# A change to a kernel

A Trainium2 kernel in raw Bass. Each change is traced through the code before it is run; then its result is given, and at the end why.

## The inputs

The reference program's inputs, by name, type and shape:

~~~text
x: float32 [16, 256, 256]
ctx_1024: float32 [16, 77, 256]
L0_xattn_Wq: float32 [256, 256]
L0_xattn_bq: float32 [256]
L0_xattn_Wk: float32 [256, 256]
L0_xattn_bk: float32 [256]
L0_xattn_Wv: float32 [256, 256]
L0_xattn_bv: float32 [256]
L0_xattn_Wo: float32 [256, 256]
L0_xattn_bo: float32 [256]
L0_ffn_gate_w: float32 [8, 256]
L0_ffn_lb_bias: float32 [8]
L0_ffn_w1: float32 [8, 256, 256]
L0_ffn_w2: float32 [8, 256, 256]
L0_ffn_cfc: float32 [256, 256]
L0_ffn_cproj: float32 [256, 256]
~~~

## The kernel

This version passes the check below. Parts that the changes do not touch are left out, as marked.

~~~python
from contextlib import ExitStack
import concourse.bass as bass
import numpy as np
from concourse import mybir
F32 = mybir.dt.float32
BF16 = mybir.dt.bfloat16
I32 = mybir.dt.int32
U32 = mybir.dt.uint32
ALU = mybir.AluOpType
ACT = mybir.ActivationFunctionType
AX = mybir.AxisListType
P = 128
NK = 77
NH = 16
DH = 16
D = 256
KC = D // P
T = 2
TOK = T * P
E = 8
SW = 80
ROUNDS = 4
SPARE = 18
BANK = 512
SB = 3
ORDER = (8, 0, 1, 2, 3, 4, 5, 6, 7)
EXPERTS = E + 1
LN_EPS = 1e-5
class Signal:
    def __init__(self, sem, per):
        self.sem, self.per = sem, per
    def at(self, b, k=None):
        k = self.per if k is None else max(k, 0)
        value = (b + 1) * self.per + k
        return max(value, 0) if isinstance(value, int) else value
def xattn_moe_kernel(nc, x, ctx_in, wq, wk, wv, wo, bq, bk, bv, bo, gate_w, lb_bias, w1, w2, cfc, cproj,
                     ident_in, head_of_in, iota_in, keep_in, inv_k_in, out):
    NB = x.shape[0]
    sw_dram = nc.dram_tensor("sw_scratch", [E, TOK], F32, kind="Internal").ap()
    with ExitStack() as stack:
        def sb(name, shape, dt=F32):
            return stack.enter_context(nc.sbuf_tensor(name, shape, dt))
        def ps(name, shape):
            return stack.enter_context(nc.psum_tensor(name, shape, F32))
        signals = []
        def sig(name, per=1):
            signals.append(Signal(stack.enter_context(nc.semaphore(name)), per))
            return signals[-1]
        def plain(name):
            return stack.enter_context(nc.semaphore(name))
# ... lines 51 to 54 left out
        bq_sb, bk_sb = sb("bq_sb", [P, KC]), sb("bk_sb", [P, KC])
        bv_sb = sb("bv_sb", [NK, D])
        bo_sb = sb("bo_sb", [P, D])
        lb_sb = sb("lb_sb", [P, E])
        ident = sb("ident", [P, P])
        head_of = sb("head_of", [P, 8])
        iota = sb("iota", [P, E])
        keep = sb("keep", [P, NH * 8])
        inv_k = sb("inv_k", [P, NH * 8])
        ones = sb("ones", [P, 1])
        half_pow, neg_half_pow = sb("half_pow", [P, T * E]), sb("neg_half_pow", [P, T])
        x_sb = sb("x_sb", [P, 2, T, D])
        ctx_sb = sb("ctx_sb", [NK, D])
        ctxT = sb("ctxT", [P, KC, NK])
        kT = sb("kT", [P, KC, NK])
        k_diag = sb("k_diag", [P, KC, 8, NK])
        v_pad = sb("v_pad", [NK, 2, NH, 2 * DH])
        ln_stats, ln_mv, ln_rstd = sb("ln_stats", [P, T, 6]), sb("ln_mv", [P, T, 2]), sb("ln_rstd", [P, T])
        ln_veps = sb("ln_veps", [P, T])
        xn = sb("xn", [P, T, D])
        xnT = sb("xnT", [P, KC, TOK])
        qT = sb("qT", [P, KC, TOK])
        S = sb("S", [P, 2, T, NH, NK])
        top8 = sb("top8", [P, T, NH, 8])
        csum = sb("csum", [P, T, NH * 8])
        bounds = sb("bounds", [P, T, NH * 8])
        tau = sb("tau", [P, 2, T, NH])
        over = sb("over", [P, T, NH, NK])
        attn = sb("attn", [P, T, NH, NK])
        signs = sb("signs", [P, T, NH, SW], BF16)
        fold_a, fold_b = sb("fold_a", [P, T, NH, SW // 2], BF16), sb("fold_b", [P, T * NH, SW // 4], BF16)
        fsum, asum, den = (sb(n, [P, T * NH]) for n in ("fsum", "asum", "den"))
        rden, step = sb("rden", [P, T * NH]), sb("step", [P, T * NH])
        spare_f, spare_n, spare_r = (sb(f"spare_{n}", [P, T * NH]) for n in "fnr")
        tol, late, late_any = sb("tol", [P, T * NH]), sb("late", [P, T * NH]), sb("late_any", [P, 1])
        late_count = sb("late_count", [1, 1], I32)
        attnT = sb("attnT", [NK, T, NH, P])
        OT = sb("OT", [P, KC, TOK])
        xb = sb("xb", [P, 2, T, D])
# ... lines 94 to 127 left out
        logits_done, logits_sigm = sig("logits_done"), sig("logits_sigm")
        swT_done, swT_taken = sig("swT_done"), sig("swT_taken")
        k_diag_ready = sig("k_diag_ready")
        s_done, s_taken = sig("s_done", T), sig("s_taken", T)
# ... lines 132 to 134 left out
        tau_first, tau_ready = sig("tau_first", T), sig("tau_ready", ROUNDS)
        over_ready, relu_done, sign_done = (sig(n, ROUNDS * T) for n in ("over_ready", "relu_done", "sign_done"))
        f_summed, signs_folded = sig("f_summed", ROUNDS * T), sig("signs_folded", ROUNDS * T)
# ... lines 138 to 147 left out
        def x_loads(b):
            return 8 * b + 16
        def rt(r, t):
            return r * T + t + 1
        def row(ap, n):
            return ap.rearrange("(a n) -> a n", a=1).broadcast_to([n, ap.shape[0]])
        def chunked(w):
            return w.rearrange("(k p) n -> p k n", p=P)
# ... lines 156 to 160 left out
        N_ATT_LOADS = 4 + 10
        N_CONSTS = 7
        def turns(eng, turn, first=None):
            turn(0, 0, 1, new=True)
            if first is not None:
                first()
            turn(1, 1, 0, new=True, mid=True)
            turn(2, 0, 1, new=True, mid=True, late=True)
            with eng.Fori(3, NB - 1, 2) as b:
                turn(b, 1, 0, new=True, mid=True, late=True, old=True)
                turn(b + 1, 0, 1, new=True, mid=True, late=True, old=True)
            turn(NB - 1, 1, 0, new=True, mid=True, late=True, old=True)
            turn(NB, 0, 1, mid=True, late=True, old=True)
            turn(NB + 1, 1, 0, late=True, old=True)
            turn(NB + 2, 0, 1, old=True)
        @block.sync
        def _(sp):
            def load(b, p):
                sp.wait_ge(ctxT_done.sem, ctxT_done.at(b - 1))
                stand(sp)
                sp.dma_start(ctx_sb[:], ctx_in[b]).then_inc(ctx_loaded.sem, 16)
                sp.wait_ge(xn_ready.sem, xn_ready.at(b - 2))
                stand(sp)
                sp.wait_ge(xb_ready.sem, xb_ready.at(b - 2))
                stand(sp)
                sp.dma_start(x_sb[:, p], x[b].rearrange("(t p) d -> p t d", p=P)).then_inc(x_loaded[p], 16)
            def spread_weights(f, p):
                sp.wait_ge(swT_taken.sem, swT_taken.at(f))
                stand(sp)
                sp.dma_start(sw_dram[:], swT[:]).then_inc(sw_stored.sem, 16)
                sp.wait_ge(sw_stored.sem, sw_stored.at(f))
                stand(sp)
                sp.wait_ge(gated.sem, gated.at(f - 2))
                stand(sp)
                sp.dma_start(sw_all[:, p, 0:E, :],
                             sw_dram.rearrange("(a e) n -> a (e n)", a=1).broadcast_to([P, E * TOK])
                             ).then_inc(sw_spread.sem, 16)
            def store(f):
                sp.wait_ge(y_ready.sem, y_ready.at(f))
                stand(sp)
                sp.dma_start(out[f].rearrange("(t p) d -> p t d", p=P), y[:]).then_inc(out_stored.sem, 16)
            def turn(b, p, q, new=False, late=False, old=False):
                if new:
                    load(b + 1, q)
                if late:
                    spread_weights(b - 2, p)
                if old:
                    store(b - 3)
            sp.dma_start(ctx_sb[:], ctx_in[0]).then_inc(ctx_loaded.sem, 16)
            sp.dma_start(x_sb[:, 0], x[0].rearrange("(t p) d -> p t d", p=P)).then_inc(x_loaded[0], 16)
            for dst, src in ((wk_sb, wk), (wv_sb, wv), (wq_sb, wq), (wo_sb, wo)):
                sp.dma_start(dst[:], chunked(src)).then_inc(w_att, 16)
            turn(0, 0, 1, new=True)
            turn(1, 1, 0, new=True)
            turn(2, 0, 1, new=True, late=True)
            with sp.Fori(3, NB - 3, 2) as b:
                turn(b, 1, 0, new=True, late=True, old=True)
                turn(b + 1, 0, 1, new=True, late=True, old=True)
            for b in range(NB - 3, NB + 3):
                turn(b, b % 2, 1 - b % 2, new=b < NB - 1, late=b < NB + 2, old=True)
            sp.wait_ge(out_stored.sem, out_stored.at(NB - 1))
        @block.gpsimd
        def _(pool):
            for s in signals:
                pool.sem_inc(s.sem, s.per)
            pool.sem_inc(x_loaded[1], 8)
            for t, v in ((ones, 1.0), (half_pow, 0.5), (neg_half_pow, -0.5), (v_pad, 0.0),
                         (signs[:, :, :, NK:SW - 1], 26.0), (signs[:, :, :, SW - 1:], 25.0),
                         (sw_all[:, :, E, :], 1.0)):
                pool.memset(t[:], v).then_inc(consts, 1)
            pool.dma_start(w1_sb[:, 0:E], w1.rearrange("e (k p) n -> p e k n", p=P)).then_inc(w_ffn, 16)
            pool.dma_start(w1_sb[:, E], chunked(cfc)).then_inc(w_ffn, 16)
            pool.dma_start(w2_sb[:, 0:E], w2.rearrange("e (k p) n -> p e k n", p=P)).then_inc(w_ffn, 16)
            pool.dma_start(w2_sb[:, E], chunked(cproj)).then_inc(w_ffn, 16)
            pool.dma_start(gate_sb[:], chunked(gate_w)).then_inc(w_ffn, 16)
            pool.wait_ge(w_att, 16 * N_ATT_LOADS)
            pool.wait_ge(consts, N_CONSTS)
# ... lines 238 to 240 left out
            def new_keys(b):
                pool.wait_ge(k_taken.sem, k_taken.at(b))
                pool.wait_ge(s_done.sem, s_done.at(b - 1))
                pool.tensor_tensor(k_diag[:],
                                   kT[:].rearrange("p c (o k) -> p c o k", o=1).broadcast_to([P, KC, 8, NK]),
                                   head_of[:].rearrange("p (c h o) -> p c h o", c=1, o=1).broadcast_to([P, KC, 8, NK]),
                                   ALU.mult).then_inc(k_diag_ready.sem, 1)
            def new_residual(b, p):
                pool.wait_ge(x_loaded[p], x_loads(b))
                pool.wait_ge(x1_done.sem, x1_done.at(b - 2))
                pool.tensor_tensor(xb[:, p], x_sb[:, p],
                                   bo_sb[:].rearrange("p (o d) -> p o d", o=1).broadcast_to([P, T, D]),
                                   ALU.add).then_inc(xb_ready.sem, 1)
            def minus_tau(dst, p, t):
                return pool.tensor_tensor(dst, S[:, p, t],
                                          tau[:, p, t].rearrange("p (h o) -> p h o", o=1).broadcast_to([P, NH, NK]),
                                          ALU.subtract)
            def subtract(b, p, r, t):
                if r:
                    pool.wait_ge(tau_ready.sem, tau_ready.at(b, r))
                else:
                    pool.wait_ge(tau_first.sem, tau_first.at(b, t + 1))
                    pool.wait_ge(tau_ready.sem, tau_ready.at(b - 1))
                minus_tau(over[:, t], p, t).then_inc(over_ready.sem, 1)
            def mid_subtract(m, p, t):
                pool.wait_ge(tau_ready.sem, tau_ready.at(m))
                pool.wait_ge(aT_done.sem, aT_done.at(m - 1))
                minus_tau(attn[:, t], p, t).then_inc(attn_over.sem, 1)
            def late_rstd(m):
                pool.wait_ge(f_veps_ready.sem, f_veps_ready.at(m))
                pool.tensor_tensor(f_rstd[:], f_veps[:], neg_half_pow[:], ALU.pow).then_inc(f_rstd_ready.sem, 1)
            def late_weight_roots(m):
                pool.wait_ge(w_ready.sem, w_ready.at(m))
                pool.wait_ge(swT_done.sem, swT_done.at(m - 1))
                pool.tensor_tensor(sw[:].rearrange("p t e -> p (t e)"), wnorm[:].rearrange("p t e -> p (t e)"),
                                   half_pow[:], ALU.pow).then_inc(sw_ready.sem, 1)
            def turn(b, p, q, new=False, mid=False, late=False, old=False):
                if new:
                    new_rstd(b)
                    new_keys(b)
                if mid:
                    for t in range(T):
                        subtract(b - 1, q, 2, t)
                    for t in range(T):
                        subtract(b - 1, q, 3, t)
                if late:
                    late_rstd(b - 2)
                if new:
                    for t in range(T):
                        subtract(b, p, 0, t)
                if mid:
                    for t in range(T):
                        mid_subtract(b - 1, q, t)
                if late:
                    late_weight_roots(b - 2)
                if new:
                    new_residual(b, p)
                    for t in range(T):
                        subtract(b, p, 1, t)
            turns(pool, turn)
        @block.scalar
        def _(act):
            for dst, src in ((ident, ident_in), (head_of, head_of_in), (iota, iota_in), (keep, keep_in),
                             (inv_k, inv_k_in), (bq_sb, bq), (bk_sb, bk)):
                act.dma_start(dst[:], src).then_inc(w_att, 16)
            act.dma_start(bv_sb[:], row(bv, NK)).then_inc(w_att, 16)
            act.dma_start(bo_sb[:], row(bo, P)).then_inc(w_att, 16)
            act.dma_start(lb_sb[:], row(lb_bias, P)).then_inc(w_att, 16)
# ... lines 309 to 312 left out
            def new_context(b):
                act.wait_ge(ctxT_done.sem, ctxT_done.at(b))
                act.wait_ge(v_done.sem, v_done.at(b - 1))
                act.activation(ctxT[:], m_ps[:, 0, 0:KC * NK].rearrange("p (k n) -> p k n", k=KC),
                               ACT.Copy).then_inc(ctxT_taken.sem, 1)
            def new_keys(b):
                act.wait_ge(k_done.sem, k_done.at(b))
                act.wait_ge(k_diag_ready.sem, k_diag_ready.at(b - 1))
                for c in range(KC):
                    last = act.activation(kT[:, c], m_ps[:, 1, c * NK:(c + 1) * NK], ACT.Identity,
                                          bias=bk_sb[:, c:c + 1])
                last.then_inc(k_taken.sem, 1)
            def new_turned(b):
                act.wait_ge(q_done.sem, q_done.at(b - 1))
                for t in range(T):
                    act.wait_ge(xT_done.sem, xT_done.at(b, t + 1))
                    act.activation(xnT[:, :, t * P:(t + 1) * P], pair(1 - t), ACT.Copy).then_inc(xT_taken.sem, 1)
            def new_queries(b):
                act.wait_ge(s_done.sem, s_done.at(b - 1))
                for c in range(KC):
                    act.wait_ge(q_done.sem, q_done.at(b, c + 1))
                    act.activation(qT[:, c], m_ps[:, 1 - c, 0:TOK], ACT.Identity, bias=bq_sb[:, c:c + 1]
                                   ).then_inc(q_taken.sem, 1)
            def new_scores(b, p, t):
                act.wait_ge(s_done.sem, s_done.at(b, t + 1))
                act.wait_ge(attn_checked.sem, attn_checked.at(b - 2))
                flat = S[:, p, t].rearrange("p h k -> p (h k)")
                act.activation(flat[:, 0:12 * NK].rearrange("p (a n) -> p a n", a=2), s_ps[:, 0:2, 0:6 * NK],
                               ACT.Copy, scale=DH ** -0.5)
                act.activation(flat[:, 12 * NK:], s_ps[:, 2, 0:4 * NK], ACT.Copy, scale=DH ** -0.5
                               ).then_inc(s_taken.sem, 1)
            def sign_relu(b, r, t):
                act.wait_ge(over_ready.sem, over_ready.at(b, rt(r, t)))
                if r:
                    act.wait_ge(signs_folded.sem, signs_folded.at(b, rt(r - 1, t)))
                else:
                    act.wait_ge(signs_folded.sem, signs_folded.at(b - 1, rt(ROUNDS - 1, t)))
                act.activation(signs[:, t, :, 0:NK], over[:, t], ACT.Sign).then_inc(sign_done.sem, 1)
                act.wait_ge(sign_done.sem, sign_done.at(b, rt(r, t)))
                act.activation(over[:, t], over[:, t], ACT.Relu).then_inc(relu_done.sem, 1)
            def mid_attention(m, t):
                act.wait_ge(attn_over.sem, attn_over.at(m, t + 1))
                act.activation(attn[:, t], attn[:, t], ACT.Relu).then_inc(attn_ready.sem, 1)
            def late_product(m, t):
                for i in range(4):
                    n = 4 * t + i
                    act.wait_ge(aT_done.sem, aT_done.at(m, n + 1))
                    act.wait_ge(o_done.sem, o_done.at(m - 1, t + 1))
                    act.activation(attnT[:, t, 4 * i:4 * i + 4, :],
                                   s_ps[0:NK, n % SB, :].rearrange("p (h n) -> p h n", h=4),
                                   ACT.Copy).then_inc(aT_taken.sem, 1)
                act.wait_ge(o_done.sem, o_done.at(m, t + 1))
                act.wait_ge(wo_done.sem, wo_done.at(m - 1))
                act.activation(OT[:, :, t * P:(t + 1) * P], pair(t), ACT.Copy).then_inc(o_taken.sem, 1)
            def late_turned(m, p):
                act.wait_ge(l1_done.sem, l1_done.at(m - 2))
                for t in range(T):
                    act.wait_ge(x1T_done.sem, x1T_done.at(m, t + 1))
                    act.activation(x1nT[:, p, :, t * P:(t + 1) * P], pair(t), ACT.Copy).then_inc(x1T_taken.sem, 1)
            def late_sigmoids(m):
                act.wait_ge(logits_done.sem, logits_done.at(m))
                act.wait_ge(w_ready.sem, w_ready.at(m - 1))
                act.activation(sigm[:].rearrange("p t e -> p (t e)"), m_ps[:, 0, 0:T * E],
                               ACT.Sigmoid).then_inc(logits_sigm.sem, 1)
            def late_roots(f):
                act.wait_ge(swT_done.sem, swT_done.at(f))
                act.wait_ge(sw_stored.sem, sw_stored.at(f - 1))
                act.activation(swT[:], m_ps[0:E, 1, 0:TOK], ACT.Copy).then_inc(swT_taken.sem, 1)
            def old_square(f, i):
                act.wait_ge(gated.sem, gated.at(f, i + 1))
                act.wait_ge(l2_done.sem, l2_done.at(f, i - 1))
                act.activation(hid[:, i % 2], g[:, i % 2], ACT.Square).then_inc(hid_ready.sem, 1)
            def turn(b, p, q, new=False, mid=False, late=False, old=False):
                def square(i):
                    if old:
                        old_square(b - 3, i)
                if new:
                    new_context(b)
                if new:
                    new_keys(b)
                if mid:
                    sign_relu(b - 1, 1, 0)
                square(0)
                if mid:
                    sign_relu(b - 1, 1, 1)
                if new:
                    new_turned(b)
                    new_queries(b)
                square(1)
                if new:
                    new_scores(b, p, 0)
                if mid:
                    sign_relu(b - 1, 2, 0)
                square(2)
                if mid:
                    sign_relu(b - 1, 2, 1)
                if new:
                    new_scores(b, p, 1)
                if late:
                    late_product(b - 2, 0)
                square(3)
                if late:
                    late_product(b - 2, 1)
                square(4)
                if mid:
                    sign_relu(b - 1, 3, 0)
                square(5)
                if mid:
                    sign_relu(b - 1, 3, 1)
                if late:
                    late_turned(b - 2, p)
                square(6)
                if late:
                    late_sigmoids(b - 2)
                if new:
                    sign_relu(b, 0, 0)
                square(7)
                if new:
                    sign_relu(b, 0, 1)
                if mid:
                    mid_attention(b - 1, 0)
                square(8)
                if mid:
                    mid_attention(b - 1, 1)
                if late:
                    late_roots(b - 2)
            turns(act, turn)
        @block.tensor
        def _(pe):
            pe.wait_ge(w_att, 16 * N_ATT_LOADS)
            pe.wait_ge(consts, N_CONSTS)
            def late_roots(f):
                pe.wait_ge(sw_ready.sem, sw_ready.at(f))
                pe.wait_ge(x1T_taken.sem, x1T_taken.at(f, 2))
                for t in range(T):
                    last = pe.transpose(m_ps[0:E, 1, t * P:(t + 1) * P], sw[:, t, :], ident[:])
                last.then_inc(swT_done.sem, 1)
            def new_context(b):
                pe.wait_ge(ctx_loaded.sem, ctx_loaded.at(b))
                pe.wait_ge(gate_chain.sem, gate_chain.at(b - 3, 1))
                pe.wait_ge(v_taken.sem, v_taken.at(b - 1))
                for k in range(KC):
                    last = pe.transpose(m_ps[:, 0, k * NK:(k + 1) * NK], ctx_sb[:, k * P:(k + 1) * P],
                                        ident[0:NK, 0:NK])
                last.then_inc(ctxT_done.sem, 1)
            def new_keys(b):
                pe.wait_ge(ctxT_taken.sem, ctxT_taken.at(b))
                pe.wait_ge(late_taken.sem, late_taken.at(b - 2))
                for c in range(KC):
                    for k in range(KC):
                        last = pe.matmul(m_ps[:, 1, c * NK:(c + 1) * NK], wk_sb[:, k, c * P:(c + 1) * P],
                                         ctxT[:, k, :], start=(k == 0), stop=(k == KC - 1))
                last.then_inc(k_done.sem, 1)
            def new_values(b, late):
                pe.wait_ge(q_taken.sem, q_taken.at(b))
                if late:
                    pe.wait_ge(o_taken.sem, o_taken.at(b - 2, 1))
                for k in range(KC):
                    last = pe.matmul(m_ps[0:NK, 0, 0:D], ctxT[:, k, :], wv_sb[:, k, :],
                                     start=(k == 0), stop=(k == KC - 1))
                last.then_inc(v_done.sem, 1)
            def new_turned(b):
                pe.wait_ge(k_taken.sem, k_taken.at(b))
                for t in range(T):
                    pe.wait_ge(xn_ready.sem, xn_ready.at(b, t + 1))
                    for k in range(KC):
                        last = pe.transpose(m_ps[:, 1 - t, k * P:(k + 1) * P], xn[:, t, k * P:(k + 1) * P], ident[:])
                    last.then_inc(xT_done.sem, 1)
            def new_queries(b):
                pe.wait_ge(xT_taken.sem, xT_taken.at(b))
                for c in range(KC):
                    for k in range(KC):
                        last = pe.matmul(m_ps[:, 1 - c, 0:TOK], wq_sb[:, k, c * P:(c + 1) * P], xnT[:, k, :],
                                         start=(k == 0), stop=(k == KC - 1))
                    last.then_inc(q_done.sem, 1)
            def new_scores(b, t):
                pe.wait_ge(q_taken.sem, q_taken.at(b))
                pe.wait_ge(k_diag_ready.sem, k_diag_ready.at(b))
                if t:
                    pe.wait_ge(s_taken.sem, s_taken.at(b, t))
                else:
                    pe.wait_ge(aT_taken.sem, aT_taken.at(b - 3))
                for c, h0, n, bank, col in ((0, 0, 6, 0, 0), (0, 6, 2, 1, 0), (1, 0, 4, 1, 2), (1, 4, 4, 2, 0)):
                    last = pe.matmul(s_ps[:, bank, col * NK:(col + n) * NK], qT[:, c, t * P:(t + 1) * P],
                                     k_diag[:, c, h0:h0 + n, :].rearrange("p h k -> p (h k)"),
                                     start=True, stop=True)
                last.then_inc(s_done.sem, 1)
            def mid_unsettled(m, late):
                pe.wait_ge(late_known.sem, late_known.at(m))
                if late:
                    pe.wait_ge(swT_taken.sem, swT_taken.at(m - 1))
                pe.matmul(m_ps[0:1, 1, 0:1], late_any[:], ones[:], start=True, stop=True).then_inc(late_done.sem, 1)
            def late_product(m, p, t, new):
                pe.wait_ge(attn_checked.sem, attn_checked.at(m))
                if new:
                    pe.wait_ge(s_taken.sem, s_taken.at(m + 2))
                else:
                    pe.wait_ge(gate_chain.sem, gate_chain.at(m - 1, 1))
                for i in range(4):
                    n = 4 * t + i
                    pe.wait_ge(aT_taken.sem, aT_taken.at(m, n - SB + 1))
                    for j in range(4):
                        last = pe.transpose(s_ps[0:NK, n % SB, j * P:(j + 1) * P], attn[:, t, 4 * i + j, :], ident[:])
                    last.then_inc(aT_done.sem, 1)
                for i in range(4):
                    pe.wait_ge(aT_taken.sem, aT_taken.at(m, 4 * t + i + 1))
                    for j in (0, 2, 1, 3):
                        h = 4 * i + j
                        c, quad = h // 8, h % 8 // 2
                        last = pe.matmul(m_ps[32 * quad:32 * quad + 32, t, c * P:(c + 1) * P], v_pad[:, p, h, :],
                                         attnT[:, t, h, :], start=(h % 2 == 0), stop=(h % 2 == 1))
                last.then_inc(o_done.sem, 1)
# ... lines 525 to 533 left out
            def late_turned(m):
                for t in range(T):
                    pe.wait_ge(x1n_ready.sem, x1n_ready.at(m, t + 1))
                    for k in range(KC):
                        last = pe.transpose(m_ps[:, t, k * P:(k + 1) * P], x1n[:, t, k * P:(k + 1) * P], ident[:])
                    last.then_inc(x1T_done.sem, 1)
# ... lines 540 to 554 left out
            def layer2(f, i):
                e = ORDER[i]
                pe.wait_ge(hid_ready.sem, hid_ready.at(f, i + 1))
                if i == 0:
                    pe.wait_ge(y_ready.sem, y_ready.at(f - 1))
                for t in range(T):
                    for c in range(KC):
                        last = pe.matmul(y_ps[:, t, :], hid[:, i % 2, c, t * P:(t + 1) * P], w2_sb[:, e, c, :],
                                         start=(i == 0 and t == 0 and c == 0),
                                         stop=(i == EXPERTS - 1 and c == KC - 1), skip_group_check=True)
                last.then_inc(l2_done.sem, 1)
            def turn(b, p, q, new=False, mid=False, late=False, old=False):
                def l1(i):
                    if old:
                        layer1(b - 3, q, i)
                def l2(i):
                    if old:
                        layer2(b - 3, i)
                l1(0)
                if new:
                    new_context(b)
                l1(1)
                if new:
                    new_keys(b)
                    new_turned(b)
                l2(0)
                if new:
                    new_queries(b)
                l1(2)
                if new:
                    new_scores(b, 0)
                l2(1)
                l1(3)
                if new:
                    new_scores(b, 1)
                l2(2)
                l1(4)
                if late:
                    late_product(b - 2, p, 0, new)
                l2(3)
                if late:
                    late_product(b - 2, p, 1, new)
# ... lines 597 to 599 left out
                if late:
                    late_output(b - 2, new)
                l2(4)
                l1(6)
                l2(5)
                if late:
                    late_turned(b - 2)
                l1(7)
                if late:
                    late_route(b - 2, p)
                l2(6)
                l1(8)
                l2(7)
                if late:
                    late_roots(b - 2)
                if mid:
                    mid_unsettled(b - 1, late)
                l2(8)
            turns(pe, turn, lambda: pe.wait_ge(w_ffn, 16 * 5))
        @block.vector
        def _(dve):
            dve.wait_ge(w_att, 16 * N_ATT_LOADS)
            dve.wait_ge(consts, N_CONSTS)
            def norm_stats(b, t, src, stats, mv, veps, chain, ready):
                dve.bn_stats(stats[:, t], src).then_inc(chain.sem, 1)
                dve.wait_ge(chain.sem, chain.at(b, 2 * t + 1))
                stand(dve)
                dve.bn_aggr(mv[:, t], stats[:, t]).then_inc(chain.sem, 1)
                dve.wait_ge(chain.sem, chain.at(b, 2 * t + 2))
                dve.tensor_scalar(veps[:, t:t + 1], mv[:, t, 1:2], LN_EPS, None, ALU.add).then_inc(ready.sem, 1)
            def normalise(t, dst, src, mv, rstd, ready):
                dve.tensor_scalar(dst[:, t], src, mv[:, t, 0:1], rstd[:, t:t + 1],
                                  ALU.subtract, ALU.mult).then_inc(ready.sem, 1)
            def new_stats(b, p):
                dve.wait_ge(x_loaded[p], x_loads(b))
                for t in range(T):
                    norm_stats(b, t, x_sb[:, p, t], ln_stats, ln_mv, ln_veps, ln_chain, veps_ready)
            def new_norm(b, p):
                dve.wait_ge(rstd_ready.sem, rstd_ready.at(b))
                dve.wait_ge(xT_done.sem, xT_done.at(b - 1))
                for t in range(T):
                    normalise(t, xn, x_sb[:, p, t], ln_mv, ln_rstd, xn_ready)
            def new_values(b, p):
                dve.wait_ge(v_done.sem, v_done.at(b))
                dve.wait_ge(o_done.sem, o_done.at(b - 2))
                src = m_ps[0:NK, 0, 0:D].rearrange("p (a j d) -> p a j d", j=2, d=DH)
                bias = bv_sb[:].rearrange("p (a j d) -> p a j d", j=2, d=DH)
                for j in range(2):
                    dst = v_pad[:, p].rearrange("p (a j) d -> p a j d", j=2)[:, :, j, j * DH:(j + 1) * DH]
                    dve.tensor_tensor(dst, src[:, :, j, :], bias[:, :, j, :], ALU.add).then_inc(v_taken.sem, 1)
            def new_tau(b, p, t):
                dve.wait_ge(s_taken.sem, s_taken.at(b, t + 1))
                stand(dve)
                for h in range(NH):
                    last = dve.max(top8[:, t, h], S[:, p, t, h])
                last.then_inc(top_chain.sem, 1)
                dve.wait_ge(top_chain.sem, top_chain.at(b, 3 * t + 1))
                top = top8[:, t].rearrange("p h k -> p (h k)")
                dve.tensor_tensor_scan(csum[:, t], keep[:], top, 0.0, ALU.mult, ALU.add).then_inc(top_chain.sem, 1)
                dve.wait_ge(top_chain.sem, top_chain.at(b, 3 * t + 2))
                dve.scalar_tensor_tensor(bounds[:, t], csum[:, t], -1.0, inv_k[:], ALU.add, ALU.mult
                                         ).then_inc(top_chain.sem, 1)
                dve.wait_ge(top_chain.sem, top_chain.at(b, 3 * t + 3))
                dve.tensor_reduce(tau[:, p, t], bounds[:, t].rearrange("p (h k) -> p h k", k=8), AX.X, ALU.max
                                  ).then_inc(tau_first.sem, 1)
            def newton(b, p, r, between):
                n0 = 4 * r
                for t in range(T):
                    dve.wait_ge(sign_done.sem, sign_done.at(b, rt(r, t)))
                    dve.tensor_tensor(fold_a[:, t], signs[:, t, :, 0:SW // 2], signs[:, t, :, SW // 2:], ALU.add
                                      ).then_inc(signs_folded.sem, 1)
                    dve.wait_ge(relu_done.sem, relu_done.at(b, rt(r, t)))
                    dve.tensor_reduce(fsum[:, t * NH:(t + 1) * NH], over[:, t], AX.X, ALU.add
                                      ).then_inc(f_summed.sem, 1)
                dve.wait_ge(signs_folded.sem, signs_folded.at(b, rt(r, 1)))
                halves = fold_a[:].rearrange("p t h k -> p (t h) k")
                dve.tensor_tensor(fold_b[:], halves[:, :, 0:SW // 4], halves[:, :, SW // 4:], ALU.add
                                  ).then_inc(newton_chain.sem, 1)
                between()
                dve.wait_ge(newton_chain.sem, newton_chain.at(b, n0 + 1))
                dve.tensor_reduce(den[:], fold_b[:], AX.X, ALU.add).then_inc(newton_chain.sem, 1)
                dve.wait_ge(newton_chain.sem, newton_chain.at(b, n0 + 2))
                dve.reciprocal(rden[:], den[:]).then_inc(newton_chain.sem, 1)
                dve.wait_ge(newton_chain.sem, newton_chain.at(b, n0 + 3))
                dve.scalar_tensor_tensor(step[:], fsum[:], -1.0, rden[:], ALU.add, ALU.mult
                                         ).then_inc(newton_chain.sem, 1)
                dve.wait_ge(newton_chain.sem, newton_chain.at(b, n0 + 4))
                dve.scalar_tensor_tensor(flat(tau[:, p]), step[:], 2.0, flat(tau[:, p]), ALU.mult, ALU.add
                                         ).then_inc(tau_ready.sem, 1)
            def flat(ap):
                return ap.rearrange("p t h -> p (t h)")
            def mid_tolerance(m, p):
                tau_m = flat(tau[:, p])
                dve.wait_ge(tau_ready.sem, tau_ready.at(m))
                dve.scalar_tensor_tensor(tol[:], tau_m, -1.0, tau_m, ALU.mult, ALU.max).then_inc(late_chain.sem, 1)
                dve.wait_ge(late_chain.sem, late_chain.at(m, 1))
                dve.tensor_scalar(tol[:], tol[:], 1.0, 5e-7, ALU.max, ALU.mult).then_inc(late_chain.sem, 1)
                dve.wait_ge(late_chain.sem, late_chain.at(m, 2))
                dve.tensor_tensor(tol[:], tol[:], den[:], ALU.mult).then_inc(late_chain.sem, 1)
            def mid_check(m):
                for t in range(T):
                    dve.wait_ge(attn_ready.sem, attn_ready.at(m, t + 1))
                    dve.tensor_reduce(asum[:, t * NH:(t + 1) * NH], attn[:, t], AX.X, ALU.add
                                      ).then_inc(attn_summed.sem, 1)
                dve.wait_ge(late_chain.sem, late_chain.at(m, 3))
                dve.wait_ge(attn_summed.sem, attn_summed.at(m))
                dve.scalar_tensor_tensor(late[:], asum[:], -1.0, tol[:], ALU.add, ALU.is_gt
                                         ).then_inc(late_chain.sem, 1)
                dve.wait_ge(late_chain.sem, late_chain.at(m, 4))
                dve.tensor_reduce(late_any[:], late[:], AX.X, ALU.add).then_inc(late_known.sem, 1)
            def late_verdict(m):
                dve.wait_ge(late_done.sem, late_done.at(m))
                dve.tensor_copy(late_count[:], m_ps[0:1, 1, 0:1]).then_inc(late_taken.sem, 1)
            def late_settle(m, p):
                dve.wait_ge(late_taken.sem, late_taken.at(m))
                stand(dve)
                count = dve.value_load(late_count[0:1, 0:1], min_val=0, max_val=P * T * NH)
                with dve.If(count > 0):
                    spare_steps(p)
                dve.engine_nop().then_inc(attn_checked.sem, 1)
            def spare_steps(p):
# ... lines 721 to 723 left out
                K = 9
                with dve.Fori(0, SPARE) as s:
                    dve.tensor_tensor(all_r, all_s, tau_row, ALU.subtract).then_inc(spare_step, 1)
                    dve.wait_ge(spare_step, s * K + 1)
                    dve.tensor_scalar(all_r, all_r, 0.0, None, ALU.max).then_inc(spare_step, 1)
                    dve.wait_ge(spare_step, s * K + 2)
                    dve.tensor_reduce(spare_f[:], all_r, AX.X, ALU.add).then_inc(spare_step, 1)
                    dve.wait_ge(spare_step, s * K + 3)
                    dve.tensor_tensor(all_r, all_s, tau_row, ALU.is_gt).then_inc(spare_step, 1)
                    dve.wait_ge(spare_step, s * K + 4)
                    dve.tensor_reduce(spare_n[:], all_r, AX.X, ALU.add).then_inc(spare_step, 1)
                    dve.wait_ge(spare_step, s * K + 5)
                    dve.tensor_scalar(spare_n[:], spare_n[:], 1.0, None, ALU.max).then_inc(spare_step, 1)
# ... lines 737 to 741 left out
                    dve.wait_ge(spare_step, s * K + 8)
                    dve.tensor_tensor(tau_m, tau_m, spare_f[:], ALU.add).then_inc(spare_step, 1)
                    dve.wait_ge(spare_step, s * K + 9)
                    stand(dve)
                dve.tensor_tensor(all_r, all_s, tau_row, ALU.subtract).then_inc(spare_step, 1)
                dve.wait_ge(spare_step, SPARE * K + 1)
                dve.tensor_scalar(all_r, all_r, 0.0, None, ALU.max).then_inc(spare_step, 1)
                dve.wait_ge(spare_step, SPARE * K + 2)
                dve.sem_clear(spare_step)
            def late_stats(m, p):
                dve.wait_ge(xb_ready.sem, xb_ready.at(m))
                for t in range(T):
                    dve.wait_ge(wo_done.sem, wo_done.at(m, t + 1))
                    dve.tensor_tensor(x1[:, p, t], m_ps[:, t, 0:D], xb[:, p, t], ALU.add).then_inc(x1_done.sem, 1)
                for t in range(T):
                    dve.wait_ge(x1_done.sem, x1_done.at(m, t + 1))
                    norm_stats(m, t, x1[:, p, t], f_stats, f_mv, f_veps, f_chain, f_veps_ready)
            def late_norm(m, p):
                dve.wait_ge(f_rstd_ready.sem, f_rstd_ready.at(m))
                for t in range(T):
                    normalise(t, x1n, x1[:, p, t], f_mv, f_rstd, x1n_ready)
            def late_gate(m):
                dve.wait_ge(logits_sigm.sem, logits_sigm.at(m))
                dve.tensor_tensor(biased[:], m_ps[:, 0, 0:T * E].rearrange("p (t e) -> p t e", t=T),
                                  lb_sb[:].rearrange("p (o e) -> p o e", o=1).broadcast_to([P, T, E]),
                                  ALU.add).then_inc(gate_chain.sem, 1)
                dve.wait_ge(gate_chain.sem, gate_chain.at(m, 1))
                stand(dve)
# ... lines 770 to 784 left out
                for t in range(T):
                    last = dve.scalar_tensor_tensor(chosen[:, t], iota[:], best_f[:, t, 1:2], first[:, t],
                                                    ALU.is_equal, ALU.add)
                last.then_inc(gate_chain.sem, 1)
                dve.wait_ge(gate_chain.sem, gate_chain.at(m, 6))
                dve.tensor_tensor(wsel[:], sigm[:], chosen[:], ALU.mult).then_inc(gate_chain.sem, 1)
                dve.wait_ge(gate_chain.sem, gate_chain.at(m, 7))
                dve.tensor_reduce(wsum[:], wsel[:], AX.X, ALU.add).then_inc(gate_chain.sem, 1)
                dve.wait_ge(gate_chain.sem, gate_chain.at(m, 8))
                dve.tensor_scalar(wsum[:], wsum[:], 1e-6, None, ALU.add).then_inc(gate_chain.sem, 1)
                dve.wait_ge(gate_chain.sem, gate_chain.at(m, 9))
                dve.reciprocal(wrec[:], wsum[:]).then_inc(gate_chain.sem, 1)
# ... lines 797 to 801 left out
            def old_gates(f, p, i):
                e = ORDER[i]
                if i == 1:
                    dve.wait_ge(sw_spread.sem, sw_spread.at(f))
                dve.wait_ge(l1_done.sem, l1_done.at(f, i + 1))
                dve.wait_ge(hid_ready.sem, hid_ready.at(f, i - 1))
                dve.scalar_tensor_tensor(g[:, i % 2], h_ps[:, i % 2], 0.0,
                                         sw_all[:, p, e:e + 1, :].broadcast_to([P, KC, TOK]),
                                         ALU.max, ALU.mult).then_inc(gated.sem, 1)
            def old_finish(f, p):
                dve.wait_ge(l2_done.sem, l2_done.at(f))
                dve.wait_ge(out_stored.sem, out_stored.at(f - 1))
                for t in range(T):
                    dve.tensor_tensor(y[:, t], y_ps[:, t, :], x1[:, p, t], ALU.add).then_inc(y_ready.sem, 1)
            def turn(b, p, q, new=False, mid=False, late=False, old=False):
                def gates(i):
                    if old:
                        old_gates(b - 3, q, i)
                if late:
                    late_verdict(b - 2)
                if new:
                    new_stats(b, p)
                if late:
                    late_settle(b - 2, p)
                gates(0)
                if new:
                    new_norm(b, p)
                if mid:
                    newton(b - 1, q, 1, lambda: gates(1))
                else:
                    gates(1)
                gates(2)
                if new:
                    new_tau(b, p, 0)
                if mid:
                    newton(b - 1, q, 2, lambda: gates(3))
                else:
                    gates(3)
                if new:
                    new_tau(b, p, 1)
                gates(4)
                if new:
                    new_values(b, p)
                if late:
                    late_stats(b - 2, p)
                gates(5)
                if late:
                    late_norm(b - 2, p)
                if mid:
                    newton(b - 1, q, 3, lambda: gates(6))
                    mid_tolerance(b - 1, q)
                else:
                    gates(6)
                if late:
                    late_gate(b - 2)
                gates(7)
                if new:
                    newton(b, p, 0, lambda: gates(8))
                else:
                    gates(8)
                if mid:
                    mid_check(b - 1)
                if old:
                    old_finish(b - 3, q)
            turns(dve, turn)
def kernel(**inputs):
    import concourse.bacc as bacc
    from concourse.bass_utils import run_bass_kernel_spmd
    a = {k.replace("L0_xattn_", "").replace("L0_ffn_", ""): np.ascontiguousarray(v) for k, v in inputs.items()}
    def turned(w):
        return np.ascontiguousarray(np.swapaxes(w, -1, -2))
    arrays = {
# ... lines 874 to 879 left out
        "iota": np.tile(np.arange(E, dtype=np.float32), (P, 1)),
        "keep": np.tile(np.array([0] + [1] * 7, np.float32), (P, NH)),
        "inv_k": np.tile((1.0 / np.arange(1, 9)).astype(np.float32), (P, NH)),
    }
    nc = bacc.Bacc("TRN2", target_bir_lowering=False, num_devices=1)
    args = [nc.dram_tensor(f"in_{n}", v.shape, mybir.dt.from_np(v.dtype), kind="ExternalInput").ap()
            for n, v in arrays.items()]
    out = nc.dram_tensor("out_y", a["x"].shape, F32, kind="ExternalOutput").ap()
# ... lines 888 to 891 left out
~~~

## The check

Each version is built for the chip and then run in the instruction-level simulator with its race detector on. The run must end, and the outputs must be finite and agree with the reference within bounds. A version can fail by a data race, a semaphore race, a deadlock, NaN or inf, wrong values, a read of memory that it has not written, or a refusal by the build. The simulator fills memory that was never written with NaN and refuses most reads of bytes that still belong to an earlier tile.

## Change 1, to the kernel above

~~~diff
--- before.py
+++ after.py
@@ -79,9 +79,9 @@
         csum = sb("csum", [P, T, NH * 8])
         bounds = sb("bounds", [P, T, NH * 8])
         tau = sb("tau", [P, 2, T, NH])
-        over = sb("over", [P, T, NH, NK])
+        over = sb("over", [P, 2, T, NH, NK])
         attn = sb("attn", [P, T, NH, NK])
-        signs = sb("signs", [P, T, NH, SW], BF16)
+        signs = sb("signs", [P, 2, T, NH, SW], BF16)
         fold_a, fold_b = sb("fold_a", [P, T, NH, SW // 2], BF16), sb("fold_b", [P, T * NH, SW // 4], BF16)
         fsum, asum, den = (sb(n, [P, T * NH]) for n in ("fsum", "asum", "den"))
         rden, step = sb("rden", [P, T * NH]), sb("step", [P, T * NH])
@@ -225,7 +225,7 @@
                 pool.sem_inc(s.sem, s.per)
             pool.sem_inc(x_loaded[1], 8)
             for t, v in ((ones, 1.0), (half_pow, 0.5), (neg_half_pow, -0.5), (v_pad, 0.0),
-                         (signs[:, :, :, NK:SW - 1], 26.0), (signs[:, :, :, SW - 1:], 25.0),
+                         (signs[:, :, :, :, NK:SW - 1], 26.0), (signs[:, :, :, :, SW - 1:], 25.0),
                          (sw_all[:, :, E, :], 1.0)):
                 pool.memset(t[:], v).then_inc(consts, 1)
             pool.dma_start(w1_sb[:, 0:E], w1.rearrange("e (k p) n -> p e k n", p=P)).then_inc(w_ffn, 16)
@@ -260,8 +260,8 @@
                     pool.wait_ge(tau_ready.sem, tau_ready.at(b, r))
                 else:
                     pool.wait_ge(tau_first.sem, tau_first.at(b, t + 1))
-                    pool.wait_ge(tau_ready.sem, tau_ready.at(b - 1))
-                minus_tau(over[:, t], p, t).then_inc(over_ready.sem, 1)
+                    pool.wait_ge(tau_ready.sem, tau_ready.at(b - 2))
+                minus_tau(over[:, p, t], p, t).then_inc(over_ready.sem, 1)
             def mid_subtract(m, p, t):
                 pool.wait_ge(tau_ready.sem, tau_ready.at(m))
                 pool.wait_ge(aT_done.sem, aT_done.at(m - 1))
@@ -280,23 +280,24 @@
                     new_keys(b)
                 if mid:
                     for t in range(T):
-                        subtract(b - 1, q, 2, t)
-                    for t in range(T):
                         subtract(b - 1, q, 3, t)
-                if late:
-                    late_rstd(b - 2)
                 if new:
                     for t in range(T):
                         subtract(b, p, 0, t)
+                if late:
+                    late_rstd(b - 2)
                 if mid:
                     for t in range(T):
                         mid_subtract(b - 1, q, t)
+                if new:
+                    for t in range(T):
+                        subtract(b, p, 1, t)
                 if late:
                     late_weight_roots(b - 2)
                 if new:
                     new_residual(b, p)
                     for t in range(T):
-                        subtract(b, p, 1, t)
+                        subtract(b, p, 2, t)
             turns(pool, turn)
         @block.scalar
         def _(act):
@@ -341,15 +342,15 @@
                                ACT.Copy, scale=DH ** -0.5)
                 act.activation(flat[:, 12 * NK:], s_ps[:, 2, 0:4 * NK], ACT.Copy, scale=DH ** -0.5
                                ).then_inc(s_taken.sem, 1)
-            def sign_relu(b, r, t):
+            def sign_relu(b, p, r, t):
                 act.wait_ge(over_ready.sem, over_ready.at(b, rt(r, t)))
                 if r:
                     act.wait_ge(signs_folded.sem, signs_folded.at(b, rt(r - 1, t)))
                 else:
-                    act.wait_ge(signs_folded.sem, signs_folded.at(b - 1, rt(ROUNDS - 1, t)))
-                act.activation(signs[:, t, :, 0:NK], over[:, t], ACT.Sign).then_inc(sign_done.sem, 1)
+                    act.wait_ge(signs_folded.sem, signs_folded.at(b - 2))
+                act.activation(signs[:, p, t, :, 0:NK], over[:, p, t], ACT.Sign).then_inc(sign_done.sem, 1)
                 act.wait_ge(sign_done.sem, sign_done.at(b, rt(r, t)))
-                act.activation(over[:, t], over[:, t], ACT.Relu).then_inc(relu_done.sem, 1)
+                act.activation(over[:, p, t], over[:, p, t], ACT.Relu).then_inc(relu_done.sem, 1)
             def mid_attention(m, t):
                 act.wait_ge(attn_over.sem, attn_over.at(m, t + 1))
                 act.activation(attn[:, t], attn[:, t], ACT.Relu).then_inc(attn_ready.sem, 1)
@@ -388,13 +389,12 @@
                         old_square(b - 3, i)
                 if new:
                     new_context(b)
-                if new:
                     new_keys(b)
                 if mid:
-                    sign_relu(b - 1, 1, 0)
+                    sign_relu(b - 1, q, 2, 0)
                 square(0)
                 if mid:
-                    sign_relu(b - 1, 1, 1)
+                    sign_relu(b - 1, q, 2, 1)
                 if new:
                     new_turned(b)
                     new_queries(b)
@@ -402,38 +402,38 @@
                 if new:
                     new_scores(b, p, 0)
                 if mid:
-                    sign_relu(b - 1, 2, 0)
+                    sign_relu(b - 1, q, 3, 0)
                 square(2)
-                if mid:
-                    sign_relu(b - 1, 2, 1)
                 if new:
                     new_scores(b, p, 1)
+                if mid:
+                    sign_relu(b - 1, q, 3, 1)
+                square(3)
                 if late:
                     late_product(b - 2, 0)
-                square(3)
+                square(4)
                 if late:
                     late_product(b - 2, 1)
-                square(4)
-                if mid:
-                    sign_relu(b - 1, 3, 0)
+                if new:
+                    sign_relu(b, p, 0, 0)
                 square(5)
-                if mid:
-                    sign_relu(b - 1, 3, 1)
+                if new:
+                    sign_relu(b, p, 0, 1)
                 if late:
                     late_turned(b - 2, p)
+                if mid:
+                    mid_attention(b - 1, 0)
                 square(6)
+                if mid:
+                    mid_attention(b - 1, 1)
                 if late:
                     late_sigmoids(b - 2)
-                if new:
-                    sign_relu(b, 0, 0)
                 square(7)
                 if new:
-                    sign_relu(b, 0, 1)
-                if mid:
-                    mid_attention(b - 1, 0)
+                    sign_relu(b, p, 1, 0)
                 square(8)
-                if mid:
-                    mid_attention(b - 1, 1)
+                if new:
+                    sign_relu(b, p, 1, 1)
                 if late:
                     late_roots(b - 2)
             turns(act, turn)
@@ -497,10 +497,9 @@
                                      k_diag[:, c, h0:h0 + n, :].rearrange("p h k -> p (h k)"),
                                      start=True, stop=True)
                 last.then_inc(s_done.sem, 1)
-            def mid_unsettled(m, late):
+            def late_unsettled(m):
                 pe.wait_ge(late_known.sem, late_known.at(m))
-                if late:
-                    pe.wait_ge(swT_taken.sem, swT_taken.at(m - 1))
+                pe.wait_ge(swT_taken.sem, swT_taken.at(m - 1))
                 pe.matmul(m_ps[0:1, 1, 0:1], late_any[:], ones[:], start=True, stop=True).then_inc(late_done.sem, 1)
             def late_product(m, p, t, new):
                 pe.wait_ge(attn_checked.sem, attn_checked.at(m))
@@ -571,6 +570,8 @@
                     if old:
                         layer2(b - 3, i)
                 l1(0)
+                if late:
+                    late_unsettled(b - 2)
                 if new:
                     new_context(b)
                 l1(1)
@@ -610,11 +611,9 @@
                 l2(6)
                 l1(8)
                 l2(7)
+                l2(8)
                 if late:
                     late_roots(b - 2)
-                if mid:
-                    mid_unsettled(b - 1, late)
-                l2(8)
             turns(pe, turn, lambda: pe.wait_ge(w_ffn, 16 * 5))
         @block.vector
         def _(dve):
@@ -666,10 +665,10 @@
                 n0 = 4 * r
                 for t in range(T):
                     dve.wait_ge(sign_done.sem, sign_done.at(b, rt(r, t)))
-                    dve.tensor_tensor(fold_a[:, t], signs[:, t, :, 0:SW // 2], signs[:, t, :, SW // 2:], ALU.add
+                    dve.tensor_tensor(fold_a[:, t], signs[:, p, t, :, 0:SW // 2], signs[:, p, t, :, SW // 2:], ALU.add
                                       ).then_inc(signs_folded.sem, 1)
                     dve.wait_ge(relu_done.sem, relu_done.at(b, rt(r, t)))
-                    dve.tensor_reduce(fsum[:, t * NH:(t + 1) * NH], over[:, t], AX.X, ALU.add
+                    dve.tensor_reduce(fsum[:, t * NH:(t + 1) * NH], over[:, p, t], AX.X, ALU.add
                                       ).then_inc(f_summed.sem, 1)
                 dve.wait_ge(signs_folded.sem, signs_folded.at(b, rt(r, 1)))
                 halves = fold_a[:].rearrange("p t h k -> p (t h) k")
@@ -817,29 +816,30 @@
                 def gates(i):
                     if old:
                         old_gates(b - 3, q, i)
+                if new:
+                    new_stats(b, p)
+                gates(0)
                 if late:
                     late_verdict(b - 2)
                 if new:
-                    new_stats(b, p)
+                    new_norm(b, p)
                 if late:
                     late_settle(b - 2, p)
-                gates(0)
-                if new:
-                    new_norm(b, p)
-                if mid:
-                    newton(b - 1, q, 1, lambda: gates(1))
+                if mid:
+                    newton(b - 1, q, 2, lambda: gates(1))
                 else:
                     gates(1)
                 gates(2)
                 if new:
                     new_tau(b, p, 0)
-                if mid:
-                    newton(b - 1, q, 2, lambda: gates(3))
+                gates(3)
+                if new:
+                    new_tau(b, p, 1)
+                if mid:
+                    newton(b - 1, q, 3, lambda: gates(4))
+                    mid_tolerance(b - 1, q)
                 else:
-                    gates(3)
-                if new:
-                    new_tau(b, p, 1)
-                gates(4)
+                    gates(4)
                 if new:
                     new_values(b, p)
                 if late:
@@ -847,20 +847,19 @@
                 gates(5)
                 if late:
                     late_norm(b - 2, p)
-                if mid:
-                    newton(b - 1, q, 3, lambda: gates(6))
-                    mid_tolerance(b - 1, q)
+                if new:
+                    newton(b, p, 0, lambda: gates(6))
                 else:
                     gates(6)
+                if mid:
+                    mid_check(b - 1)
+                gates(7)
                 if late:
                     late_gate(b - 2)
-                gates(7)
-                if new:
-                    newton(b, p, 0, lambda: gates(8))
+                if new:
+                    newton(b, p, 1, lambda: gates(8))
                 else:
                     gates(8)
-                if mid:
-                    mid_check(b - 1)
                 if old:
                     old_finish(b - 3, q)
             turns(dve, turn)
~~~

### Trace

**Step 1. The hunks in order.**
- Allocations: `over` becomes `[P, 2, T, NH, NK]` and `signs` becomes `[P, 2, T, NH, SW]`.
- Pool constants: the two `signs` memsets gain an index. There are still 7 increments of `consts`.
- `subtract`: round 0 waits `tau_ready.at(b - 2)` instead of `b - 1`, and it writes `over[:, p, t]`.
- Pool `turn`: now (b-1, round 3), (b, 0), `late_rstd`, `mid_subtract`, (b, 1), `late_weight_roots`, `new_residual`, (b, 2).
- `sign_relu`: takes `p`, and round 0 waits `signs_folded.at(b - 2)`.
- Scalar `turn`: the rounds are moved among the `square(i)` calls, and `mid_attention` comes earlier.
- Tensor: `mid_unsettled` becomes `late_unsettled(b - 2)` after `l1(0)` (bank 1 of `m_ps`, `late_done`). `l2(8)` goes before `late_roots`.
- `newton`: reads `signs[:, p, t]` and `over[:, p, t]`.
- Vector `turn`: `late_verdict`, `late_settle`, the newton rounds, `mid_check` and `late_gate` are moved.

**Step 2. Space and operands.** `over` grows by 2·16·77·4 = 9856 bytes per partition and `signs` by 2·16·80·2 = 5120, together 14976. The total cannot be formed, because declarations are left out. The memset slice `signs[:, :, :, :, NK:SW - 1]` has free dimensions 2, 2, 16, 2, and the outer three step evenly by 80, so four free pairs suffice. The pads of both halves are written before the first fold, since Vector waits `consts` for 7. Nothing is refused on the printed lines.

**Step 3. Can Pool overwrite `over` while batch b-2 is still reading it?** `over[:, p]` was last used by batch b-2. `tau_ready.at(b - 2)` stands for its fourth tau update. That update follows both fsum reductions, and each reduction waited `relu_done`. For b=0 the value is max(-4+4, 0) = 0, and nothing has used the slot. For `signs`, `signs_folded.at(b - 2)` covers all eight folds of b-2. The slot reuse is closed by these two waits.

**Step 4. Do the shared counters keep their order across batches?** In turn b Pool increments `over_ready` for (b-1, 3), (b, 0), (b, 1), (b, 2). Scalar does the signs for (b-1, 2), (b-1, 3), (b, 0), (b, 1), and Vector runs newton in that same order. Every batch finishes its four rounds before the next batch adds its own first count, so `at(b, rt(r, t))` names the right increment.

**Step 5. The moved verdict matmul on bank 1.** `late_unsettled(m)` waits `late_known.at(m)`, which comes from `mid_check` in turn m+1, and `swT_taken.at(m - 1)`, the last reader of bank 1 in that turn. The next writer is `new_keys`, which waits `late_taken.at(b - 2)`, so the Vector read is finished. With no `new`, `late_product` is next on that bank and waits `attn_checked`, which follows `late_taken`. Could Vector block before the verdict? It runs `new_stats` and `gates(0)`, which needs only `l1(0)`, and `l1(0)` precedes `late_unsettled`. No cycle arises here.

**Step 6. Each `newton` has a gate inside it; does Scalar supply both of its signs before it needs that gate?** `newton` first loops over both t with `dve.wait_ge(sign_done.sem, sign_done.at(b, rt(r, t)))`, then issues `fold_b`, and only then calls `between()`. On Scalar, `old_square(f, i)` begins with `act.wait_ge(gated.sem, gated.at(f, i + 1))`, so square i needs gate i. Both signs of a round must therefore stand before the square of the gate inside it.
- newton(b-1, 2) holds gates(1). `sign_relu(b - 1, q, 2, 1)` comes before `square(1)`. Good.
- newton(b-1, 3) holds gates(4). `sign_relu(b - 1, q, 3, 1)` comes before `square(3)`. Good.
- newton(b, 0) holds gates(6). `sign_relu(b, p, 0, 1)` comes after `square(5)` and before `square(6)`. Good.
- newton(b, 1) holds gates(8). Scalar's tail reads `square(7)`, `sign_relu(b, p, 1, 0)`, `square(8)`, `sign_relu(b, p, 1, 1)`. The second sign stands after the square that needs gate 8.

**Step 7. That last case by hand.** Turns 0 to 2 have no `old`, so `square` and `gates` do nothing, and the signs of round 1 reach Vector. Turn 3 has `new` and `old` both, with b=3 and f=0.
- Vector enters `newton(3, 1, 1, lambda: gates(8))`. For t=0 it waits `sign_done` at (3+1)·8 + rt(1,0) = 32+3 = 35. Scalar supplies this after `square(7)`.
- For t=1 it waits `sign_done` at 32+4 = 36. Only the Sign activation of `sign_relu(3, 1, 1, 1)` makes the count 36.
- Scalar is at `square(8)`, which is `old_square(0, 8)`, and waits `gated.at(0, 9)`. The declaration of `gated` is left out. Its increments are one per `old_gates` call, nine per batch, with per = 9 the value is 9+9 = 18, and the ninth comes from gates(8).
- gates(8) is the `between()` of the very newton that is waiting for 36.

Could anything else make either count? `gated` is incremented only in `old_gates` among the printed lines, and `sign_done` only in `sign_relu`. After the initial preset neither has another source. Could Scalar go round its own wait? Its queue is strict FIFO according to the Trainium skill's TensorE page, so the later Sign cannot pass the waiting Square. The wait is a cycle between Vector and Scalar.

**Step 8. Did the old order avoid this?** There gates(8) sat in `newton(b, p, 0, ...)`, and `sign_relu(b, 0, 1)` stood before `square(8)`. The removed order was what broke the cycle, so the count in step 7 is consistent with the passing code.

**Step 9. Is turn 3 reached?** Its earlier parts need the following.
- Pool's `subtract(3, 1, 1, t)` waits `tau_ready` after newton(3, 0), which step 6 clears. `late_weight_roots` and `subtract(b, p, 2, t)` come later on Pool and do not hold back round 1.
- `late_gate` waits `logits_sigm`, and `late_sigmoids` stands before `square(7)` on Scalar. `mid_check` waits `attn_ready`, from `mid_attention` before and after `square(6)`.
- `gates(7)` needs `l1(7)` and the earlier squares, none of which need gate 8.

The unseen `layer1` and `late_route` waits could only stop the run sooner. They cannot supply gate 8.

**Step 10. Remaining places.** `mid_subtract` still waits `aT_done.at(m - 1)` before overwriting `attn`. `late_settle` now follows `new_norm`, and `attn_checked` still guards `S` and the transposes. The inside of `spare_steps` is partly left out, so its scratch use is not judged. Moving `l2(8)` before `late_roots` makes Tensor wait for `square(8)` first, which places it behind the same cycle.

**Step 11. Weighing.** The double-buffering, the counter order and bank 1 hold on the printed lines. The cycle in turn 3 holds on every schedule: Vector waits for `sign_done` 36, Scalar waits for gate 8, and each stands behind the other. No data fault was found before it. The forecast is that the run stops in the first turn that has both `new` and `old`, as a deadlock.

Verdict before the run: it deadlocks (chance of passing: 2 in 100).

### Result

The version deadlocked.

~~~text
DeadlockException: Deadlock detected!
simulate(): machine quiescent with 26 timeline(s) still parked — deadlock:
  Core 0: DVE waits for ACT, ACT waits for DVE.
  The program has branches, so an instruction said to be still to come may never run.
  Core 0: DVE is stuck at I-4248 (TensorTensor, kernel.py:668): sign_done (Sem144) is 35 and must be >
~~~

## Trying a fix

Steps 6 and 7 found this fault: DVE's wait on `sign_done` at 35 is `newton(3, 1, 1, ...)` wanting 36, withheld by ACT at `square(8)`. The message is cut before the bound. A repair must put `sign_relu(b, p, 1, 1)` before `square(8)`; the other rounds already have that order.

~~~diff
--- before.py
+++ after.py
@@ -432,7 +432,6 @@
                 if new:
                     sign_relu(b, p, 1, 0)
+                    sign_relu(b, p, 1, 1)
                 square(8)
-                if new:
-                    sign_relu(b, p, 1, 1)
                 if late:
                     late_roots(b - 2)
~~~

Both round 1 signs now precede the square that needs gate 8. The second sign needs only `over_ready` from Pool, which follows newton(b, 0), and the fold of round 0; neither needs gate 8. No count, wait or allocation changes. Batch order on `sign_done` stays. What remains is a fault behind the old stop, such as a wait in the left-out `layer1` or scratch in `spare_steps`. The printed waits show no further cycle, so a pass is likely. Chance of passing: 88 in 100.

The patched version passed the check.

The pass confirms that the stop is gone and shows no second fault behind it; the left-out waits and any fault the check cannot see stay unproven, and the patched version was not run on a chip. The patch cures the fault: `newton` also waits `relu_done` before `between()`, so moving Sign and Relu together adds no needless order. It gives up `square(8)` between the two halves of round 1. The try's "must" was too strict: issuing `gates(8)` on Vector before `newton(b, p, 1, ...)` would also break this cycle on the printed lines (not run). The other printed rounds need no mending.

## Why change 1 failed

The deciding rule comes from the code's waits, together with the Trainium skill's statement that ScalarE and VectorE queues are strict FIFO: whatever `newton` awaits from Scalar before `between()` must stand there ahead of the square that needs the gate inside. Before the change, gate 8 sat in round 0, whose signs both stood ahead of `square(8)`. A chip following those queues would hang too (not run).

The trace in hindsight. The forecast before the run was right; steps 6 and 7 decided it. One side statement is false. Step 5 says of `gates(0)` that it "needs only `l1(0)`"; `old_gates` also waits `hid_ready.at(f, i - 1)`, which for i = 0 clamps to the previous batch's full count, met by the earlier turn. Step 7's per = 9 for `gated` rested on a left-out declaration, though the cycle needs only that gate 8 gives the ninth increment. The result settles step 9's doubt: the left-out `layer1` and `late_route` did not stop the run before turn 3's second sign. Since the patched version passed, the slot reuse of steps 3 and 4 and the bank 1 move of step 5 raised no failure in the simulator.

To carry over. When calls on two in-order queues are reshuffled and one queue issues a callback inside a routine, check that every signal the routine awaits from the other queue before that callback is given there ahead of the instruction that waits for the callback.
